# A change to a kernel

A Trainium2 kernel in raw Bass. Each change is traced through the code before it is run; then its result is given, and at the end why.

## The inputs

From the reference program:

~~~python
kernel_name = 'mk_conv_preact_d4_conv_nchw64_r2_ce2bee'
~~~

The reference program's inputs, by name, type and shape:

~~~text
x: float32 [4, 32, 96, 96]
L0_conv_w_qkv: float32 [96, 32]
L0_conv_rel_h: float32 [1, 14, 1, 4]
L0_conv_rel_w: float32 [1, 1, 14, 4]
L1_conv_offset_w: float32 [18, 32, 3, 3]
L1_conv_offset_b: float32 [18]
L1_conv_mask_w: float32 [9, 32, 3, 3]
L1_conv_mask_b: float32 [9]
L1_conv_dcn_w: float32 [32, 32, 3, 3]
L2_conv_w1: float32 [32, 32, 16, 16, 2]
L2_conv_w2: float32 [32, 32, 16, 16, 2]
L2_conv_lin1_w: float32 [1024, 128]
L2_conv_lin1_b: float32 [128]
L2_conv_lin2_w: float32 [128, 32]
L2_conv_lin2_b: float32 [32]
L3_conv_w_hidden: float32 [192, 32, 1, 1]
L3_conv_b_hidden: float32 [192]
L3_conv_w_dw: float32 [192, 1, 3, 3]
L3_conv_b_dw: float32 [192]
L3_conv_w_out: float32 [32, 64, 1, 1]
L3_conv_b_out: float32 [32]
~~~

## The kernel

This version passes the check below. Parts that the changes do not touch are left out, as marked.

~~~python
from contextlib import ExitStack, contextmanager
import numpy as np
import concourse.bass as bass
from concourse import mybir
F=mybir.dt.float32; ALU=mybir.AluOpType; ACT=mybir.ActivationFunctionType; AX=mybir.AxisListType
B, C, H, W = 4, 32, 96, 96
P = B * C
NPIX = H * W
ds = bass.ds
XPARTS = 6
@contextmanager
def when(eng, flag):
    if flag is None:
        yield
# ... lines 15 to 20 stand in the diff
        stats = ctx.enter_context(nc.sbuf_tensor(name + "_stats", [P, 18, 6], F))
        agg = ctx.enter_context(nc.sbuf_tensor(name + "_agg", [P, 8], F))
        var_ready = ctx.enter_context(nc.semaphore(name + "_var_ready"))
        root_ready = ctx.enter_context(nc.semaphore(name + "_root_ready"))
        step_done = ctx.enter_context(nc.semaphore(name + "_step_done"))
        x_in = [ctx.enter_context(nc.semaphore(name + f"_x_in{k}")) for k in range(XPARTS if x_dram is not None else 0)]
        if loads:
            const_in = ctx.enter_context(nc.semaphore(name + "_const_in"))
        if blocks:
            zeros_done = ctx.enter_context(nc.semaphore(name + "_zeros_done"))
        block = ctx.enter_context(nc.Block())
        mean, var, std, rstd, t = (agg[:, k:k + 1] for k in range(5))
        @block.gpsimd
        def _(pool):
            with when(pool, far):
                if zeroed is not None:
                    nc.gpsimd.memset(zeroed, 0.0).then_inc(zeros_done, 1)
                nc.gpsimd.memset(xpad[:, 0:pad, :], 0.0)
                nc.gpsimd.memset(xpad[:, H + pad:, :], 0.0)
                nc.gpsimd.memset(xpad[:, pad:H + pad, 0:pad], 0.0)
                nc.gpsimd.memset(xpad[:, pad:H + pad, W + pad:wide], 0.0)
        @block.sync
        def _(sp):
            with when(sp, far):
                if x_dram is not None:
                    for k in range(XPARTS):
                        part = slice(k * NPIX // XPARTS, (k + 1) * NPIX // XPARTS)
                        sp.dma_start(x_sb[:, part], x_dram[:, part]).then_inc(x_in[k], 16)
                for to, source in loads:
                    sp.dma_start(to, source).then_inc(const_in, 16)
                if blocks:
                    sp.wait_ge(zeros_done, 1)
                for to, source in blocks:
                    sp.dma_start(to, source).then_inc(const_in, 16)
                if len(loads) + len(blocks) > 0:
                    sp.wait_ge(const_in, 16 * (len(loads) + len(blocks)))
        @block.vector
        def _(dve):
            with when(dve, far):
                for k in range(18):
                    if x_dram is not None and k % (18 // XPARTS) == 0:
                        dve.wait_ge(x_in[k // (18 // XPARTS)], 16)
                    nc.vector.bn_stats(stats[:, k, :], x_sb[:, k * 512:(k + 1) * 512]).then_inc(step_done, 1)
                dve.wait_ge(step_done, 18)
# ... lines 65 to 78 left out
                nc.vector.tensor_scalar(xpad[:, pad:H + pad, pad:W + pad],
                                        x_sb[:, :].rearrange("p (h w) -> p h w", h=H),
                                        mean, rstd, ALU.subtract, ALU.mult)
        @block.scalar
        def _(act):
            with when(act, far):
                act.wait_ge(var_ready, 1)
                nc.scalar.activation(std, var, ACT.Sqrt).then_inc(root_ready, 1)
BLK, HALO, HEADS = 8, 3, 4
D = C // HEADS
WIN = BLK + 2 * HALO
NK = WIN * WIN
HK = NK // 2
NWIN = (H // BLK) * (W // BLK)
Q64 = BLK * BLK
VROWS = -(-(H + 2 * HALO) ** 2 // (4 * P)) * 4 * P
def wait(eng, s, w, k, c):
    if isinstance(w, int):
        if k * w + c > 0:
            eng.wait_ge(s, k * w + c)
    else:
        eng.wait_ge(s, w * k + c)
NROW = W // BLK
HALFROW = NROW // 2
ROWPART = BLK * W // 2
PARTS = NPIX // ROWPART
VSRING = 4
AHEAD = 3
def stage_attention(nc, x_dram, x_sb, rowstats, wqkvT, rel, halves, headmask, ident_d, q_dram, v_dram):
    PADDED = H + 2 * HALO
    VGROUP = 4 * P
    NVG = -(-PADDED * PADDED // VGROUP)
    XROWS = -(-NVG * VGROUP // PADDED)
    with ExitStack() as outer:
        sb = lambda n, s, dt=F: outer.enter_context(nc.sbuf_tensor("at_" + n, s, dt))
        xp = sb("xp", [P, XROWS, PADDED])
        kp = sb("kp", [P, PADDED, PADDED])
        wbd = sb("wbd", [P, 3, P])
        relc = sb("relc", [P, WIN])
        relhw = sb("relhw", [P, WIN, WIN])
        half = sb("half", [P, 2])
        hm = sb("hm", [P, HEADS])
        ident = sb("ident", [P, P])
        stage_norm(nc, "gn0", x_sb, xp, HALO, x_dram=x_dram,
                   loads=((relc[:, :], rel), (half[:, :], halves), (hm[:, :], headmask), (ident[:, :], ident_d)),
                   zeroed=wbd[:, :, :], blocks=[(wbd[C * b:C * b + C, :, C * b:C * b + C], wqkvT) for b in range(B)])
        with ExitStack() as ctx:
            sem = lambda n: ctx.enter_context(nc.semaphore("ap_" + n))
            ps = [ctx.enter_context(nc.psum_tensor(f"ap_ps{i}", [P, 512], F)) for i in range(4)]
            vps = [ctx.enter_context(nc.psum_tensor(f"ap_vps{i}", [P, 512], F)) for i in range(2)]
            vrow = [ctx.enter_context(nc.sbuf_tensor(f"ap_vrow{i}", [P, 4, P], F)) for i in range(2)]
            qrow = [ctx.enter_context(nc.sbuf_tensor(f"ap_qrow{i}", [P, NROW, Q64], F)) for i in range(2)]
            keys_done, keys_out, queries_done, queries_out = sem("keys_done"), sem("keys_out"), sem("queries_done"), sem("queries_out")
            stored = [sem("stored0"), sem("stored1")]
            values_done, values_out = sem("values_done"), sem("values_out")
            block = ctx.enter_context(nc.Block())
            KROWS = PADDED // 3
            @block.sync
            def _(sp):
                with sp.Fori(0, NROW // 2) as i:
                    for s in range(2):
                        sp.wait_ge(queries_out, i * 4 + (2 * s + 2))
                        sp.dma_start(q_dram[:, ds(i * 2 + s, 1), :, :].rearrange("p y x q -> p (y x) q"), qrow[s][:, :, :]).then_inc(stored[s], 16)
                for g in range(NVG):
                    sp.wait_ge(values_out, g + 1)
                    sp.dma_start(v_dram[g * VGROUP:(g + 1) * VGROUP, :].rearrange("(a p) c -> p a c", a=4), vrow[g % 2][:, :, :]).then_inc(stored[g % 2], 16)
                for s in range(2):
                    sp.wait_ge(stored[s], 16 * (NROW // 2 + (NVG + 1 - s) // 2))
            @block.vector
            def _(dve):
                nc.vector.tensor_scalar(relhw[:, :, :], relc[:, :].unsqueeze(2).broadcast_to([P, WIN, WIN]),
                                        half[:, 0:1], None, ALU.mult).then_inc(keys_out, 1)
                dve.wait_ge(keys_out, 1)
                nc.vector.scalar_tensor_tensor(relhw[:, :, :], relc[:, :].unsqueeze(1).broadcast_to([P, WIN, WIN]),
                                               half[:, 1:2], relhw[:, :, :], ALU.mult, ALU.add)
                with dve.Fori(0, KROWS // 2) as i:
                    for s in range(2):
                        dve.wait_ge(keys_done, i * 2 + s + 1)
                        nc.vector.tensor_copy(kp[:, ds(i * 6 + 3 * s, 3), :],
                                              ps[s][:, 0:3 * PADDED].rearrange("p (r c) -> p r c", r=3)).then_inc(keys_out, 1)
            @block.scalar
            def _(act):
                def half_row(i, r, h, j):
                    act.wait_ge(queries_done, i * 4 + (2 * r + h + 1))
                    if h == 0 and j is not None:
                        wait(act, stored[r], j, 16, 0)
                    nc.scalar.activation(qrow[r][:, :, 32 * h:32 * h + 32].rearrange("p x (r c) -> p x r c", r=4),
                                         ps[2 + h][:, 0:4 * W].rearrange("p (r x c) -> p x r c", r=4, x=NROW),
                                         ACT.Copy, scale=D ** -0.5).then_inc(queries_out, 1)
                for r in range(2):
                    for h in range(2):
                        half_row(0, r, h, None)
                with act.Fori(1, NROW // 2) as i:
                    for r in range(2):
                        for h in range(2):
                            half_row(i, r, h, i)
                for g in range(NVG):
                    act.wait_ge(values_done, g + 1)
                    if g >= 2:
                        act.wait_ge(stored[g % 2], 16 * (NROW // 2 + g // 2))
                    nc.scalar.copy(vrow[g % 2][:, :, :].rearrange("p a c -> p (a c)"), vps[g % 2][:, :]).then_inc(values_out, 1)
            @block.tensor
            def _(pe):
                def key_rows(i, s):
                    wait(pe, keys_out, i, 2, s)
                    nc.tensor.matmul(ps[s][:, 0:3 * PADDED], wbd[:, 1, :], xp[:, ds(i * 6 + 3 * s, 3), :],
                                     start=True, stop=True).then_inc(keys_done, 1)
                def query_rows(i, s):
                    wait(pe, queries_out, i, 2, s - 1)
                    nc.tensor.matmul(ps[2 + s][:, 0:4 * W], wbd[:, 0, :],
                                     xp[:, ds(i * 8 + (HALO + 4 * s), 4), HALO:HALO + W],
                                     start=True, stop=True).then_inc(queries_done, 1)
                def both(i):
                    for s in range(2):
                        key_rows(i, s)
                        query_rows(i, s)
                both(0)
                with pe.Fori(1, NROW) as i:
                    both(i)
                with pe.Fori(NROW, KROWS // 2) as i:
                    for s in range(2):
                        key_rows(i, s)
                pixels = xp[:, :, :].rearrange("p r c -> p (r c)")
                for g in range(NVG):
                    if g >= 2:
                        pe.wait_ge(values_out, g - 1)
                    for a in range(4):
# ... lines 206 to 211 stand in the diff
            qhalf = [sbc(f"qhalf{i}", [P, HALFROW, Q64]) for i in range(2)]
            kw = [sbc(f"kw{i}", [P, NK]) for i in range(2)]
            qw = [sbc(f"qw{i}", [P, HEADS, Q64]) for i in range(2)]
            vs = [sbc(f"vs{i}", [HK, 2, P]) for i in range(VSRING)]
            nmx = [sbc(f"nmx{i}", [P, B, 2]) for i in range(2)]
            sums = [sbc(f"sums{i}", [P, B, 2]) for i in range(2)]
            rs = [sbc(f"rs{i}", [P, B, 2]) for i in range(2)]
            probs = [[sbc(f"probs{i}_{p}", [P, 2, 2, NK]) for p in range(2)] for i in range(2)]
            pts = [[sbc(f"pts{i}_{p}", [HK, 2, 2, 2, 2, Q64]) for p in range(2)] for i in range(2)]
            sc = [ctx.enter_context(nc.psum_tensor(f"at_sc{p}", [P, 2, 512], F)) for p in range(2)]
            pt = [ctx.enter_context(nc.psum_tensor(f"at_pt{i}", [P, 512], F)) for i in range(2)]
            ov = [ctx.enter_context(nc.psum_tensor(f"at_ov{i}", [P, 512], F)) for i in range(2)]
            scores_ready, max_ready, exp_done, inv_ready = sem("scores_ready"), sem("max_ready"), sem("exp_done"), sem("inv_ready")
            normed, pt_ready, even_ready, odd_ready = sem("normed"), sem("pt_ready"), sem("even_ready"), sem("odd_ready")
            pv_done, keys_ready, res_step = sem("pv_done"), sem("keys_ready"), sem("res_step")
            q_loaded = [sem("q_loaded0"), sem("q_loaded1")]
            v_loaded = [sem("v_loaded0"), sem("v_loaded1")]
            block = ctx.enter_context(nc.Block())
            def there(w):
                return not isinstance(w, int) or 0 <= w < NWIN
            def rows(eng, step):
                for w in range(-AHEAD, 0):
                    step(w, 0, w)
                for x in range(NROW):
                    step(x, 0, x)
                with eng.Fori(1, NROW - 1) as gy:
                    for x in range(NROW):
                        step(gy * NROW + x, gy, x)
                for x in range(NROW):
                    step((NROW - 1) * NROW + x, NROW - 1, x)
                step(NWIN, NROW - 1, NROW)
                step(NWIN + 1, NROW - 1, NROW + 1)
            def corner(gy, x):
                over = x // NROW
                return gy * BLK + over * BLK, (x - over * NROW) * BLK
            @block.sync
            def _(sp):
                def queries(y, h):
                    if y >= 1:
                        sp.wait_ge(keys_ready, 2 * (NROW * (y - 1) + HALFROW * (h + 1)))
                    sp.dma_start(qhalf[h][:, :, :], q_dram[:, y, HALFROW * h:HALFROW * h + HALFROW, :].rearrange("p x q -> p (x q)")
                                 ).then_inc(q_loaded[h], 16)
                def values(w):
# ... lines 255 to 298 left out
            def _(dve):
# ... lines 300 to 314 left out
                def residual(w, gy, x, heads):
                    y0, x0 = corner(gy, x)
                    xv = x_sb[:, :].rearrange("p (h w) -> p h w", h=H)[:, ds(y0, BLK), ds(x0, 2 * BLK)]
                    for h in heads:
# ... lines 319 to 322 left out
                        nc.vector.scalar_tensor_tensor(
                            xv, ov[x // 2 % 2][:, 2 * Q64 * h:2 * Q64 * h + 2 * Q64].rearrange("p (r n) -> p r n", r=BLK),
                            hm[:, h:h + 1], xv, ALU.mult, ALU.add).then_inc(res_step, 1)
                def moments(row, h):
                    wait(dve, res_step, row, HEADS * NROW // 2, HEADS * NROW // 2)
                    nc.vector.bn_stats(rowstats[:, ds(row * 2 + h, 1), :].rearrange("p a n -> p (a n)"), x_sb[:, ds(row * (BLK * W) + h * ROWPART, ROWPART)])
# ... lines 329 to 381 left out
            def _(pe):
# ... lines 383 to 396 left out
                def transposed(w, p, s):
                    if p == 0:
                        may_transpose(w, 0)
                    for b in range(2):
                        for c in range(2):
                            for j in range(2):
                                if p == 0:
                                    o = P * (2 * c + j)
                                    mm = nc.tensor.transpose(pt[b][0:HK, o:o + P], probs[s][p][:, b, j, HK * c:HK * c + HK], ident[:, :])
                                for h in range(2 * p):
                                    o, r = Q64 * (4 * b + 2 * c + j), slice(Q64 * h, Q64 * h + Q64)
                                    mm = nc.tensor.transpose(pt[h][0:HK, o:o + Q64], probs[s][p][r, b, j, HK * c:HK * c + HK], ident[r, r])
                    mm.then_inc(pt_ready, 1)
                def weigh(w, g, i, c, following):
                    s = i % 2
                    if c == 0:
                        wait(pe, v_loaded[s], g, 16 * VSRING, 32 * (i // 2 + 1))
                        if i % 2 == 0:
                            wait(pe, res_step, w, HEADS // 2, -HEADS)
                        if following is not None:
                            may_transpose(following, 1)
                        else:
                            wait(pe, even_ready, w, 2, 2)
                            wait(pe, odd_ready, w, 2, 2)
                    for b in range(B):
                        mm = nc.tensor.matmul(ov[i // 2 % 2][C * b:C * b + C, :].rearrange("p (m n c) -> p m n c", n=2, c=BLK)[:, :, s, :], vs[i % VSRING][:, c, C * b:C * b + C],
                                              pts[s][b // 2][:, b % 2, c, :, :, :].rearrange("p j h q -> p (j h q)"), start=(c == 0), stop=(c == 1))
                    if c == 1:
                        mm.then_inc(pv_done, 1)
                def step(w, g, i):
                    s = i % 2
                    if there(w):
                        transposed(w, 0, s)
                    if there(w + 2):
                        scores(w + 2, 0, s)
                    if there(w + (-1)):
                        weigh(w + (-1), g, i - 1, 0, w if there(w) else None)
                    elif there(w):
                        may_transpose(w, 1)
                    if there(w):
                        transposed(w, 1, s)
                    if there(w + 2):
                        scores(w + 2, 1, s)
# ... lines 440 to 445 stand in the diff
                        step(g * VSRING + i, g, i)
                for w in range(NWIN - VSRING, NWIN + 1):
                    step(w, w // VSRING, w % VSRING)
def host_consts():
    p = np.arange(P)
    return dict(
        halves=np.stack([(p % D < D // 2), (p % D >= D // 2)], 1).astype(np.float32),
        headmask=((p % C)[:, None] // D == np.arange(HEADS)[None]).astype(np.float32),
        ident=np.eye(P, dtype=np.float32))
I32 = mybir.dt.int32
U32 = mybir.dt.uint32
TAPS = 9
TR = 8
NSTRIP, TPS = H // TR, TR * W // P
UNITS = TPS * B
EDGE = 2
TY, TX = H + 2 * EDGE, 112
TROWS = TY - 1
ENTRY = 4 * C
GROWS = 9
RING = 4
def stage_deform_far(nc, x_sb, convw, biasr, coord, base_ix, dcn, ident_d, xn_d, table, x_save, far):
    with ExitStack() as ctx:
        restored = ctx.enter_context(nc.semaphore("df_restored"))
        block = ctx.enter_context(nc.Block())
        @block.sync
        def _(sp):
            with when(sp, far):
                sp.dma_start(x_sb[:, :], x_save).then_inc(restored, 16)
                sp.wait_ge(restored, 16)
    LOADS = 16 * 3 * B
    with ExitStack() as outer:
        sb = lambda n, s, dt=F: outer.enter_context(nc.sbuf_tensor("df_" + n, s, dt))
        ident = sb("ident", [P, P])
        wc = sb("wc", [3 * C, 3, 27])
        wd = sb("wd", [P, TAPS, C])
        base = sb("base", [P, UNITS, 2, TAPS])
        bias = sb("bias", [P, 27])
        ixb = sb("ixb", [P, UNITS, TAPS])
        with ExitStack() as ctx:
            xp = ctx.enter_context(nc.sbuf_tensor("df_xp", [P, TY, TX], F))
            stage_norm(nc, "gnf", x_sb, xp, EDGE, far)
            sem = lambda n: ctx.enter_context(nc.semaphore("dt_" + n))
            rows = [ctx.enter_context(nc.sbuf_tensor(f"dt_rows{i}", [P, GROWS + 1, TX], F)) for i in range(2)]
            stage = [ctx.enter_context(nc.sbuf_tensor(f"dt_stage{i}", [TX, GROWS, B, 2, C], F)) for i in range(2)]
            zeros = ctx.enter_context(nc.sbuf_tensor("dt_zeros", [1, 64], F))
            ps = [ctx.enter_context(nc.psum_tensor(f"dt_ps{i}", [P, 4, 512], F)) for i in range(2)]
# ... lines 493 to 531 left out
            def _(act):
                with when(act, far):
# ... lines 534 to 536 left out
                    def put(g, s, j):
# ... lines 538 to 540 left out
                        nc.scalar.copy(stage[s][:, :, :, 0, :],
                                       ps[s][0:TX, :, :].rearrange("p k n -> p (k n)")[:, 0:GROWS * P].rearrange("p (y b c) -> p y b c", y=GROWS, b=B)).then_inc(staged, 1)
# ... lines 543 to 554 left out
            def _(dve):
                with when(dve, far):
                    def put(g, s, j):
# ... lines 558 to 560 left out
                        nc.vector.tensor_copy(stage[s][:, :, :, 1, :],
                                              ps[s][0:TX, :, :].rearrange("p k n -> p (k n)")[:, P:(GROWS + 1) * P].rearrange("p (y b c) -> p y b c", y=GROWS, b=B)).then_inc(lower, 1)
# ... lines 563 to 569 left out
            def _(pe):
                with when(pe, far):
                    pe.wait_ge(loaded, 16 * 6)
                    def turn(g, s):
                        wait(pe, rows_ready, g, 1, 1)
                        wait(pe, staged, g, 1, -1)
                        for y in range(GROWS + 1):
                            o = y * P
                            mm = nc.tensor.transpose(ps[s][0:TX, o // 512, o % 512:o % 512 + P], rows[s][:, y, :], ident[:, :])
# ... lines 579 to 585 left out
        with ExitStack() as ctx:
            sem = lambda n: ctx.enter_context(nc.semaphore("df_" + n))
            sbc = lambda n, s, dt=F: ctx.enter_context(nc.sbuf_tensor("df_" + n, s, dt))
            psum = lambda n, s: ctx.enter_context(nc.psum_tensor("df_" + n, s, F))
# ... lines 590 to 705 left out
            def _(dve):
                with when(dve, far):
# ... lines 708 to 752 left out
                    def residual(s, t):
                        wait(dve, mixed, s, UNITS, B * t + B)
                        xv = x_sb[:, ds(s * (TR * W) + P * t, P)]
# ... lines 756 to 840 left out
def stage_deform_near(nc, x_sb, rowstats, convw, convb, sel, bars, dcn, shifts, caps, ident_d, pixels, map_d, corner_d, x_save, far):
    with ExitStack() as ctx:
        sb = lambda n, s, dt=F: ctx.enter_context(nc.sbuf_tensor("dn_" + n, s, dt))
        sem = lambda n: ctx.enter_context(nc.semaphore("dn_" + n))
        psum = lambda n, s: ctx.enter_context(nc.psum_tensor("dn_" + n, s, F))
# ... lines 846 to 892 left out
        def _(sp):
# ... lines 894 to 936 left out
            def save(t):
                if t >= 1:
                    sp.wait_ge(saved, 16 * t)
                sp.dma_start(x_save[:, t * DPX:(t + 1) * DPX], x_sb[:, t * DPX:(t + 1) * DPX]).then_inc(saved, 16)
# ... lines 941 to 1199 left out
        def _(dve):
            def normalise(g):
# ... lines 1202 to 1208 left out
                else:
                    nc.vector.tensor_scalar(ring[:, first:first + DR, EDGE:EDGE + W], x_sb[:, DPX * g:DPX * (g + 1)].rearrange("p (h w) -> p h w", h=DR),
# ... lines 1211 to 1231 left out
            def residual(t):
                dve.wait_ge(contracted, t + 1)
                dve.wait_ge(saved, 16 * (t + 1))
                for h in range(2):
                    xv = x_sb[:, t * DPX:t * DPX + DPX].rearrange("p (r k h c) -> p h k r c", r=DR, k=NBLK, h=2)[:, h, :, :, :]
                    half = ops[:, DPX // 2 * h:DPX // 2 * (h + 1)].rearrange("p (k r c) -> p k r c", k=NBLK, r=DR)
                    nc.vector.tensor_tensor(xv, xv, half, ALU.add).then_inc(added, 1)
            def moments(t):
                dve.wait_ge(added, 2 * t + 2)
                nc.vector.bn_stats(rowstats[:, t, :], x_sb[:, t * DPX:t * DPX + DPX])
# ... lines 1242 to 1333 left out
def stage_fourier(nc, x_sb, rowstats, far, fw_d, fh_d, ch_d, ih_d, iw_d, w1, w2, lin1, b1, lin2, b2, ident_d):
    with ExitStack() as outer:
        sb = lambda n, s, dt=F: outer.enter_context(nc.sbuf_tensor("fo_" + n, s, dt))
# ... lines 1337 to 1354 left out
        with ExitStack() as ctx:
            sem = lambda n: ctx.enter_context(nc.semaphore("ff_" + n))
            sbc = lambda n, s, dt=F: ctx.enter_context(nc.sbuf_tensor("ff_" + n, s, dt))
            psum = lambda n, s: ctx.enter_context(nc.psum_tensor("ff_" + n, s, F))
# ... lines 1359 to 1362 left out
            yps = [psum(f"yps{i}", [P, 512]) for i in range(2)]
# ... lines 1364 to 1391 left out
            def _(dve):
                with when(dve, far):
                    for k in range(PARTS):
                        nc.vector.bn_stats(rowstats[:, k, :], x_sb[:, k * ROWPART:(k + 1) * ROWPART]).then_inc(redone, 1)
# ... lines 1396 to 1405 left out
                dve.wait_ge(step, 4)
                nc.vector.tensor_scalar(t, t, -0.5, 1.5, ALU.mult, ALU.add).then_inc(step, 1)
                dve.wait_ge(step, 5)
                nc.vector.tensor_tensor(rstd, rstd, t, ALU.mult).then_inc(step, 1)
                dve.wait_ge(step, 6)
                def normalise(g, s):
                    wait(dve, turned, g, 1, -1)
                    nc.vector.tensor_scalar(rows[s][:, :, :].rearrange("p r c -> p (r c)"), x_sb[:, ds(g * (LRows * W), LRows * W)],
                                            mean, rstd, ALU.subtract, ALU.mult).then_inc(rows_ready, 1)
                def keep(g, s):
                    wait(dve, turned, g, 1, 1)
                    wait(dve, y_done, g, 1, -1)
                    nc.vector.tensor_copy(xt[s][:, :, :].rearrange("p r n -> p (r n)"), tps[s][0:W, :, :].rearrange("p k n -> p (k n)")).then_inc(xt_ready, 1)
                normalise(0, 0)
                normalise(1, 1)
                keep(0, 0)
                normalise(2, 0)
                keep(1, 1)
                with dve.Fori(1, G8 // 2 - 1) as h:
                    normalise(h * 2 + 1, 1)
                    keep(h * 2, 0)
                    normalise(h * 2 + 2, 0)
                    keep(h * 2 + 1, 1)
                normalise(G8 - 1, 1)
                keep(G8 - 2, 0)
                keep(G8 - 1, 1)
                for q in range(FW // 4):
                    dve.wait_ge(yturned, q + 1)
                    nc.vector.tensor_copy(yt[:, 4 * q:4 * q + 4, :].rearrange("p f n -> p (f n)"), tps[q % 2][0:H, 0, :]).then_inc(yt_sb, 1)
            @block.scalar
            def _(act):
                act.wait_ge(var_ready, 1)
                nc.scalar.activation(std, var, ACT.Sqrt).then_inc(root_ready, 1)
                def keep(g, s):
                    wait(act, y_done, g, 1, 1)
                    nc.scalar.copy(y[:, :, ds(g * LRows, LRows)], yps[s][:, 0:LRows * FW].rearrange("p (r f) -> p f r", r=LRows)).then_inc(y_sb, 1)
                with act.Fori(0, G8 // 2) as h:
                    keep(h * 2, 0)
                    keep(h * 2 + 1, 1)
                for k in range(2):
                    act.wait_ge(z_done, k + 1)
                    nc.scalar.copy(z[:, :, 8 * k:8 * k + 8, :], zps[k][:, :].rearrange("p (y k r) -> p k y r", y=8, r=2)).then_inc(z_sb, 1)
                act.wait_ge(z_done, 3)
# ... lines 1449 to 1454 stand in the diff
                    wait(pe, xt_ready, g, 1, -1)
                    for r in range(LRows):
                        mm = nc.tensor.transpose(tps[s][0:W, r // 4, P * (r % 4):P * (r % 4) + P], rows[s][:, r, :], ident[:, :])
                    mm.then_inc(turned, 1)
                def along_width(g, s):
                    wait(pe, xt_ready, g, 1, 1)
                    wait(pe, y_sb, g, 1, -1)
                    for r in range(LRows):
                        mm = nc.tensor.matmul(yps[s][:, FW * r:FW * r + FW], xt[s][:, r, :], fw[:, :], start=True, stop=True)
                    mm.then_inc(y_done, 1)
                turn(0, 0)
                turn(1, 1)
                along_width(0, 0)
                turn(2, 0)
                along_width(1, 1)
                with pe.Fori(1, G8 // 2 - 1) as h:
                    turn(h * 2 + 1, 1)
                    along_width(h * 2, 0)
                    turn(h * 2 + 2, 0)
                    along_width(h * 2 + 1, 1)
                turn(G8 - 1, 1)
                along_width(G8 - 2, 0)
                along_width(G8 - 1, 1)
                pe.wait_ge(y_sb, G8)
                for q in range(FW // 4):
                    if q == 0:
                        pe.wait_ge(xt_ready, G8)
                    if q >= 2:
                        pe.wait_ge(yt_sb, q - 1)
                    for f in range(4):
                        mm = nc.tensor.transpose(tps[q % 2][0:H, 0, P * f:P * f + P], y[:, 4 * q + f, :], ident[:, :])
                    mm.then_inc(yturned, 1)
                for k in range(KY):
                    pe.wait_ge(yt_sb, (2 * k + 1) // 4 + 1)
                    for part in range(2):
                        mm = nc.tensor.matmul(zps[k // 8][:, 64 * (k % 8):64 * (k % 8) + 64], yt[:, 2 * k + part, :], fh[:, part, :],
                                              start=(part == 0), stop=(part == 1))
                    if k % 8 == 7:
                        mm.then_inc(z_done, 1)
                pe.wait_ge(yt_sb, FW // 4)
                for k in range(M2):
                    for part in range(2):
                        mm = nc.tensor.matmul(yps[0][:, 8 * k:8 * k + 8], yt[:, 2 * KY + M2 * part + k, :], ch[:, part, :],
                                              start=(part == 0), stop=(part == 1))
                mm.then_inc(z_done, 1)
        with ExitStack() as ctx:
            sem = lambda n: ctx.enter_context(nc.semaphore("fb_" + n))
            sbc = lambda n, s, dt=F: ctx.enter_context(nc.sbuf_tensor("fb_" + n, s, dt))
            psum = lambda n, s: ctx.enter_context(nc.psum_tensor("fb_" + n, s, F))
# ... lines 1504 to 1512 left out
            hps = psum("hps", [P, 512])
# ... lines 1514 to 1534 left out
            def _(act):
# ... lines 1536 to 1544 left out
                nc.scalar.activation(hb[:, :], hps[:, 0:B], ACT.Gelu, bias=b1s[:, 0:1]).then_inc(h_ready, 1)
# ... lines 1546 to 1557 left out
            def _(dve):
# ... lines 1559 to 1564 left out
                        nc.vector.tensor_copy(to[:, 0], v).then_inc(zstaged, 1)
                        nc.vector.tensor_scalar(to[:, 1, :, :, 0], v[:, :, :, 1], -1.0, None, ALU.mult).then_inc(zstaged, 1)
                        nc.vector.tensor_copy(to[:, 1, :, :, 1], v[:, :, :, 0]).then_inc(zstaged, 1)
                def keep(k, s):
                    wait(dve, mixed, k, 1, 1)
                    for q in range(NG):
                        nc.vector.tensor_copy(o[:, :, q, ds(k, 1), :].rearrange("p b k (y r) -> p (b k) y r", r=2),
                                              mps[s][0:C, :].rearrange("p (y q b r) -> p q b y r", y=KY, q=NG, r=2)[:, q]).then_inc(o_sb, 1)
                dve.wait_ge(zeroed, 2)
                stage(0, 0)
                stage(1, 1)
                keep(0, 0)
                with dve.Fori(0, GX // 2 - 1) as h:
                    stage(h * 2 + 2, 0)
                    keep(h * 2 + 1, 1)
                    stage(h * 2 + 3, 1)
                    keep(h * 2 + 2, 0)
                keep(GX - 1, 1)
                dve.wait_ge(c_done, 1)
                nc.vector.tensor_tensor(corr[:, :], cps[:, 0:1], b2s[:, :], ALU.add).then_inc(c_ready, 1)
                for q in range(KY // 4):
                    dve.wait_ge(oturned, q + 1)
                    nc.vector.tensor_copy(ot[:, 4 * q:4 * q + 4, :].rearrange("p y n -> p (y n)"), tps[q % 2][0:2 * KX, :]).then_inc(ot_sb, 1)
                dve.wait_ge(c_ready, 1)
                def moments(q):
                    dve.wait_ge(added, q + 1)
                    nc.vector.bn_stats(rowstats[:, q, :], x_sb[:, ROWPART * q:ROWPART * (q + 1)])
                for q in range(H // 4):
                    dve.wait_ge(back, q + 1)
                    xv = x_sb[:, 4 * W * q:4 * W * q + 4 * W]
                    nc.vector.scalar_tensor_tensor(xv, ops[q % 2][:, 0:4 * W], corr[:, 0:1], xv, ALU.add, ALU.add).then_inc(added, 1)
                    if q >= 1:
                        moments(q - 1)
                moments(H // 4 - 1)
            @block.tensor
            def _(pe):
                def mix(k, s):
                    wait(pe, staged, k, 1, 1)
                    wait(pe, zstaged, k, 3 * NG, 3 * NG)
                    wait(pe, o_sb, k, NG, -NG)
                    pe.sem_inc(mix_begun, 1)
                    for m in range(KY):
                        for part in range(2):
# ... lines 1608 to 1613 stand in the diff
                    mix(h * 2, 0)
                    mix(h * 2 + 1, 1)
                for j in range(2 * M1 * M2):
                    mm = nc.tensor.matmul(hps[:, 0:B], l1w[:, j, :], fl[:, :, j], start=(j == 0), stop=(j == 2 * M1 * M2 - 1))
                mm.then_inc(h_done, 1)
                pe.wait_ge(h_ready, 1)
                for b in range(B):
                    mm = nc.tensor.matmul(cps[C * b:C * b + C, 0:1], l2w[:, :], hb[:, b:b + 1], start=True, stop=True)
                mm.then_inc(c_done, 1)
                pe.wait_ge(sorted_, 1)
                for q in range(KY // 4):
                    if q >= 2:
                        pe.wait_ge(ot_sb, q - 1)
                    for j in range(4):
                        mm = nc.tensor.transpose(tps[q % 2][0:2 * KX, P * j:P * j + P], z2[:, 4 * q + j, :, :].rearrange("p r k -> p (r k)"), ident[:, :])
                    mm.then_inc(oturned, 1)
                for q in range(KY // 2):
                    pe.wait_ge(ot_sb, q // 2 + 1)
                    if q >= 2:
                        pe.wait_ge(g_sb, q - 1)
                    for j in range(2):
                        mm = nc.tensor.matmul(ops[q % 2][:, 2 * H * j:2 * H * j + 2 * H], ot[:, 2 * q + j, :], ih[:, :], start=True, stop=True)
                    mm.then_inc(g_done, 1)
                pe.wait_ge(g_sb, KY // 2)
                pe.wait_ge(ot_sb, KY // 4)
                def turn(q):
                    if q >= 2:
                        pe.wait_ge(gt_sb, q - 1)
                    nc.tensor.transpose(tps[q % 2][:, 0:P], g[:, 4 * q:4 * q + 4, :, :].rearrange("p h y r -> p (h y r)"), ident[:, :]).then_inc(gturned, 1)
                def along_width(q):
                    pe.wait_ge(gt_sb, q + 1)
                    if q >= 2:
                        pe.wait_ge(added, q - 1)
                    nc.tensor.matmul(ops[q % 2][:, 0:4 * W], gt[q % 2][:, 0, :], iw[:, :, :].rearrange("p a w -> p (a w)"), start=True, stop=True).then_inc(back, 1)
                turn(0)
                for q in range(H // 4):
                    if q + 1 < H // 4:
                        turn(q + 1)
                    along_width(q)
def host_l2():
    f8 = np.float64
    def cft(n, f):
        L, M = 4, 8
# ... lines 1657 to 1711 left out
def stage_fftconv(nc, x_sb, rowstats, whid, wdw, bdw, wout, bout, ones_d, dft_d, out):
    with ExitStack() as outer:
        sb = lambda n, s, dt=F: outer.enter_context(nc.sbuf_tensor("fc_" + n, s, dt))
# ... lines 1715 to 1723 left out
        with ExitStack() as ctx:
            sem = lambda n: ctx.enter_context(nc.semaphore("fc_" + n))
            sbc = lambda n, s, dt=F: ctx.enter_context(nc.sbuf_tensor("fc_" + n, s, dt))
            psum = lambda n, s: ctx.enter_context(nc.psum_tensor("fc_" + n, s, F))
# ... lines 1728 to 1737 left out
            vps = psum("vps", [P, 512])
# ... lines 1739 to 1756 left out
            def _(sp):
# ... lines 1758 to 1771 left out
                def store(s, i, n, first, last):
                    wait(sp, x_done, s, 2, 2)
                    sp.dma_start(out[:, ds(s * STRIP, STRIP)], x_sb[:, ds(s * STRIP, STRIP)]).then_inc(stored, 16)
# ... lines 1775 to 1812 left out
            def _(act):
# ... lines 1814 to 1818 left out
                def values(s, v):
# ... lines 1820 to 1822 left out
                    nc.scalar.copy(vsb[:, v % 2, HALF * (v // 2):HALF * (v // 2) + HALF], vps[:, 0:HALF]).then_inc(v_sb, 1)
# ... lines 1824 to 1839 left out
            def _(dve):
# ... lines 1841 to 1860 left out
                def residual(s, h):
                    wait(dve, out_done, s, 2, h + 1)
                    xv = x_sb[:, ds(s * STRIP + HALF * h, HALF)]
                    nc.vector.scalar_tensor_tensor(xv, ops[:, 0:HALF], bo[:, 0:1], xv, ALU.add, ALU.add).then_inc(x_done, 1)
                def normalise(k):
                    nc.vector.tensor_scalar(xp[:, TR * k + 1:TR * k + TR + 1, 1:W + 1], x_sb[:, STRIP * k:STRIP * (k + 1)].rearrange("p (h w) -> p h w", h=TR),
# ... lines 1867 to 1910 left out
            def _(pe):
# ... lines 1912 to 1928 left out
                def values(s, i, v, then=None):
                    h, a = v // 2, v % 2
                    wait(pe, v_sb, s, 4, v)
                    for b in range(2):
                        for dy in range(3):
                            if then is not None and (b, dy) == (1, 2):
                                may_forward(s, then)
                            mm = nc.tensor.matmul(vps[HID * b:HID * b + HID, 0:HALF], wk[:, dy, 2 * HID:3 * HID],
# ... lines 1937 to 1944 left out
                                o, px = slice(HID * part, HID * part + HID), slice(HID * q, HID * q + HID)
                                mm = nc.tensor.matmul(fps[o, q, :].rearrange("p (b n) -> p b n", b=B)[:, :, HID * k:HID * k + HID], dft[px, 2 * k + part, px],
                                                      qk[m][px, :, HID * k:HID * k + HID], start=True, stop=True)
                    mm.then_inc(spec_done, 1)
                def back(s, j):
                    m = j % 2
                    wait(pe, comb_done, s, 2 * NPP, 2 * j + 2)
                    wait(pe, vo_done, s, NPP, j - 1)
                    for a in range(2):
                        mm = nc.tensor.matmul(ips[m][:, P * a:P * a + P], spo[m][:, 2 * a:2 * a + 2, :].rearrange("p b n -> p (b n)"),
                                              dft[:, 4, :], start=True, stop=True)
                    mm.then_inc(back_done, 1)
                def merge(s, h):
                    wait(pe, vo_done, s, NPP, 3 * h + 3)
                    if isinstance(s, int) and s == 0 and h == 0:
                        pe.wait_ge(wo_in, 16 * B)
                    wait(pe, x_done, s, 2, h)
                    for a in range(2):
                        mm = nc.tensor.matmul(ops[:, 0:HALF], wo[:, a, :], vo[:, a, HALF * h:HALF * h + HALF], start=(a == 0), stop=(a == 1))
                    mm.then_inc(out_done, 1)
                def body(s, i, n, first, last):
                    project(s, i, n, 0)
                    if not first:
                        back(s + (-1), NPP - 2)
                    project(s, i, n, 1)
                    if not first:
                        back(s + (-1), NPP - 1)
                    values(s, i, 0, then=0)
                    forward(s, 0)
                    if not first:
                        merge(s + (-1), 1)
                    values(s, i, 1)
                    for j in range(2, NPP):
                        project(s, i, n, j, then=j - 1)
                        forward(s, j - 1)
                        if j >= 3:
                            back(s, j - 3)
                    values(s, i, 2, then=NPP - 1)
                    forward(s, NPP - 1)
                    back(s, NPP - 3)
                    values(s, i, 3)
                    merge(s, 0)
                    if last:
# ... lines 1988 to 1993 stand in the diff
def host_l3(wh, bh, wd, bdw, wo, bo):
    wh, wd = wh.reshape(192, C), wd.reshape(192, 3, 3)
    whid = np.concatenate([np.tile(wh.T, (3, 1)), np.tile(bh, (3, 1))], 0)
    t = wd.transpose(2, 1, 0)
    wdw = np.concatenate([np.repeat(t, C, 0), t], 0)
    bd = np.zeros((KS, 192), np.float32)
    bd[3 * C + 1] = bdw
    wout = wo.reshape(C, HID).T
    ones = np.zeros((3, B, H + 2, W), np.float32)
    ones[:, :, 1:H + 1] = 1
    ones[0, :, :, 0] = 0
    ones[2, :, :, W - 1] = 0
    r, c = np.arange(64) // 8, np.arange(64) % 8
    th = 2 * np.pi * (r[:, None] * r[None] + c[:, None] * c[None]) / 8
    z = np.zeros((5, P, P))
    for q in range(2):
        s = slice(64 * q, 64 * q + 64)
        z[0, s, s] = np.cos(th) + np.sin(th)
        z[1, s, s] = np.cos(th) - np.sin(th)
        z[2, s, s] = np.cos(th)
        z[3, s, s] = np.sin(th)
        z[4, s, s] = (np.cos(th) + np.sin(th)) / 64
    return dict(whid=whid, wdw=wdw, bdw=bd, wout=wout, bout=np.tile(bo, 4)[:, None], ones=ones.reshape(3, B, -1),
                dft=np.ascontiguousarray(z.transpose(1, 0, 2)).astype(np.float32))
def program(nc, a, out):
    dram = lambda n, s, dt=F: nc.dram_tensor(n, s, dt, kind="Internal").ap()
    with ExitStack() as ctx:
        x_sb = ctx.enter_context(nc.sbuf_tensor("x_sb", [P, NPIX], F))
        rowstats = ctx.enter_context(nc.sbuf_tensor("rowstats", [P, PARTS, 6], F))
        far = ctx.enter_context(nc.sbuf_tensor("far", [1, 1], I32))[:, :]
        stage_attention(nc, a["x"], x_sb, rowstats, a["wqkvT"], a["rel"], a["halves"], a["headmask"], a["ident"],
                        dram("attention_queries", [P, NROW, NROW, Q64]), dram("attention_values", [VROWS, P]))
        x_save = dram("deform_save", [P, NPIX])
        stage_deform_near(nc, x_sb, rowstats, a["near_convw"], a["near_convb"], a["near_sel"], a["near_bars"], a["dcn"], a["near_shifts"], a["near_caps"],
                          a["ident"], dram("near_pixels", [PROWS, REACH, PBLK, P]), dram("near_maps", [2, 2, B, 3 * TAPS, DPX // 2]),
                          dram("near_corners", [2, NROWS, 6 * DPX], F16), x_save, far)
        stage_deform_far(nc, x_sb, a["convw"], a["bias"], a["coord"], a["ixb"], a["dcn"], a["ident"],
                         dram("deform_image", [P, TY, TY]), dram("deform_table", [1 + B * TROWS * TX, ENTRY]), x_save, far)
        stage_fourier(nc, x_sb, rowstats, far, a["fw"], a["fh"], a["ch"], a["ih"], a["iw"], a["w1"], a["w2"],
                      a["lin1"], a["b1"], a["lin2"], a["b2"], a["ident"])
        stage_fftconv(nc, x_sb, rowstats, a["whid"], a["wdw"], a["bdw"], a["wout"], a["bout"], a["ones"], a["dft"], out)
def kernel(**inputs):
    import concourse.bacc as bacc
    from concourse.bass_utils import run_bass_kernel_spmd
# ... lines 2038 to 2051 left out
    out = nc.dram_tensor("out", [P, NPIX], F, kind="ExternalOutput").ap()
# ... lines 2053 to 2055 left out
~~~

## The check

Each version is built for the chip and then run in the instruction-level simulator with its race detector on. The run must end, and the outputs must be finite and agree with the reference within bounds. A version can fail by a data race, a semaphore race, a deadlock, NaN or inf, wrong values, a read of memory that it has not written, or a refusal by the build. The simulator fills memory that was never written with NaN and refuses most reads of bytes that still belong to an earlier tile.

## Change 1, to the kernel above

~~~diff
--- before.py
+++ after.py
@@ -15,6 +15,9 @@
     else:
         with eng.If(eng.value_load(flag, min_val=0, max_val=1) > 0):
             yield
+def keep_warm(nc, bank, tile, n):
+    for _ in range(n):
+        nc.tensor.matmul(bank[:, 0:512], tile[:, 0:P], tile[:, 0:512], start=True, stop=True)
 def stage_norm(nc, name, x_sb, xpad, pad, far=None, x_dram=None, loads=(), zeroed=None, blocks=()):
     wide = xpad.shape[2]
     with ExitStack() as ctx:
@@ -206,6 +209,7 @@
                         o = g * VGROUP + a * P
                         mm = nc.tensor.matmul(vps[g % 2][:, P * a:P * a + P], pixels[:, o:o + P], wbd[:, 2, :], start=True, stop=True)
                     mm.then_inc(values_done, 1)
+                keep_warm(nc, ps[0], x_sb, 5)
         with ExitStack() as ctx:
             sem = lambda n: ctx.enter_context(nc.semaphore("at_" + n))
             sbc = lambda n, s, dt=F: ctx.enter_context(nc.sbuf_tensor("at_" + n, s, dt))
@@ -440,6 +444,7 @@
                     if there(w + (-1)):
                         weigh(w + (-1), g, i - 1, 1, None)
                 for w in range(-2, 2 * VSRING):
+                    keep_warm(nc, ov[1], x_sb, {-2: 3, -1: 3, 0: 2}.get(w, 0))
                     step(w, w // VSRING, w % VSRING)
                 with pe.Fori(2, NWIN // VSRING - 1) as g:
                     for i in range(VSRING):
@@ -1449,6 +1454,7 @@
                 nc.scalar.copy(flat[:, :, :, :], yps[0][:, 0:2 * M1 * M2].rearrange("p (b a r) -> p a b r", b=M2, r=2)).then_inc(z_sb, 1)
             @block.tensor
             def _(pe):
+                keep_warm(nc, yps[0], x_sb, 10)
                 pe.wait_ge(loaded_first, 64)
                 def turn(g, s):
                     wait(pe, rows_ready, g, 1, 1)
@@ -1608,6 +1614,7 @@
                             mm = nc.tensor.matmul(mps[s][0:C, ZM * m:ZM * m + ZM], wst[s][:, :, m, part],
                                                   zst[s][:, part, m, :, :, :], start=(part == 0), stop=(part == 1))
                     mm.then_inc(mixed, 1)
+                keep_warm(nc, hps, x_sb, 10)
                 mix(0, 0)
                 mix(1, 1)
                 with pe.Fori(1, GX // 2) as h:
@@ -1988,6 +1995,7 @@
                         back(s, NPP - 2)
                         back(s, NPP - 1)
                         merge(s, 1)
+                keep_warm(nc, vps, x_sb, 12)
                 pe.wait_ge(const_in, 80)
                 pe.wait_ge(zeros_done, 5)
                 strips(pe, body)
~~~

### Trace

1. Hunks in order.
   - Hunk 1 adds `keep_warm`: n fp32 matmuls, `tile[:, 0:P]` stationary, `tile[:, 0:512]` moving, into `bank[:, 0:512]`. It has no wait and no increment.
   - Hunk 2: five into `ps[0]` at the end of the first attention PE stream, reading `x_sb`.
   - Hunk 3: 3, 3 and 2 into `ov[1]` before steps w = -2, -1, 0.
   - Hunk 4: ten into `yps[0]`, before `loaded_first`.
   - Hunk 5: ten into `hps`, before `mix(0, 0)`.
   - Hunk 6: twelve into `vps`, before `const_in`.

2. Operands. `x_sb` is [P, 9216] fp32. The stationary is 128x128 and the moving operand is 128x512. The output is 512 fp32, which is 2048 bytes, exactly one bank; the Trainium skill's PSUM page gives that as the limit for one matmul. Every target is declared `[P, 512]`. `start=True, stop=True` makes each one overwrite. The form is legal.

3. Is `x_sb` written before the first read, in hunk 2? `stage_norm` loads it in six parts. The vector stream waits on `x_in[k]` at 16 for each part, and that block closes before the "ap_" block opens. In the "ap_" block no printed stream writes `x_sb`. The read is covered.

4. Who else touches `ps[0]` in that block? PE writes it in `key_rows(i, 0)`. DVE reads it in `tensor_copy(kp[...], ps[s][:, 0:3 * PADDED]...)`, 306 columns, incrementing `keys_out`. Queries use `ps[2 + s]` and values use `vps`.

5. `keys_out` by numbers. The relhw op makes it 1, and copy n = 2i+s then makes it n+2. PADDED = 102, KROWS = 34, so i runs 0 to 16.
   - First trip, `key_rows(0, 0)` waits for 0, so no wait is emitted; `key_rows(0, 1)` waits for 1.
   - Middle trip, `key_rows(8, 0)` waits for 16, which is copy 14, the previous reader of `ps[0]`. That protects the bank.
   - Last trip, `key_rows(16, 0)` waits for 32 (copy 30) and `key_rows(16, 1)` waits for 33 (copy 31).
   The last read of `ps[0]` is copy 32, which brings `keys_out` to 34. PE never waits for 34 or more.

6. Could another wait cover copy 32 before hunk 2's matmuls? After the key loop PE runs NVG = ceil(10404/512) = 21 value groups. Their only wait is `pe.wait_ge(values_out, g - 1)`, reaching 19 at g = 20. `values_out` comes from ACT, which waits on `values_done`, `stored` and `queries_done`. `stored` comes from SP's DMAs, issued after `queries_out` and `values_out`. None of these chains passes through DVE after copy 32; no printed wait outside PE and DVE names `keys_out` at all.

7. So DVE's copy 32, released by `keys_done` at 33, reads `ps[0][:, 0:306]` while the first added matmul writes `ps[0][:, 0:512]` on PE with no ordering edge. The 21 value groups make it likely that the copy ends sooner in time, but elapsed time is not a semaphore. The skill's PSUM page says two engines in one bank and quadrant at once collide and that the hardware does not arbitrate.

8. Hunk 3. Is `ov[1]` in use at w = -2 to 0? `weigh` picks `ov[i // 2 % 2]`, so `ov[1]` is first written for window 2, later on the same PE queue. `residual` on DVE reads `ov` and writes `x_sb` for finished windows, whose `pv_done` follows all eight added matmuls; the wait in lines 319 to 322 is left out. The skill's TensorE page states that matmuls complete in program order. No conflict is visible.

9. Hunk 4. `yps[0]` is first used by `along_width(0, 0)` later on PE, and ACT reads it after `y_done`. DVE only reads `x_sb` in the printed lines of this block. This closes.

10. Hunk 5. `hps` is next written by the `l1w` group with `start=(j == 0)`, and ACT's Gelu read depends on that group through `h_done`, its wait being in left-out lines. `x_sb` is written only after `dve.wait_ge(back, q + 1)`, and `back` is incremented by PE matmuls long after these ten. Ordered.

11. Hunk 6. `vps` is next written by `values(s, ...)`, with ACT's copy after it. `x_sb` is updated in `residual` after `wait(dve, out_done, s, 2, h + 1)`, which PE raises later. Ordered in the printed lines.

12. Weighing: five of the six additions are the earliest PE work in their bank. The one at the tail of the key/value block is not: the final `ps[0]` evacuation has no edge to it. Values would probably remain right, since the copy normally finishes first, so a race report is the expected first failure.

Verdict before the run: it fails with a data race (chance of passing: 10 in 100).

### Result

The version failed with a data race.

~~~text
PsumBankConflict: PSUM bank conflict (core 0): PE WRITE(ap_ps0) and the earlier DVE READ(ap_ps0) both use PSUM bank 0, partitions 0-31, and nothing orders them: the earlier instruction is DVE instruction #61 and engine PE is only synchronized with DVE instructions through #60.
Prior Instruction I-227 : DVE TensorCopy out=[dt.float32@at_kp_set:R[DVE_tmp_234][[10404, 128], [1, 306]]] in=[dt.float32@ap_ps0_set:[[512, 128], [1, 306]]]  update:S[ap_keys_out]++1
Current Instruction I-550 :  PE Matmult out=[dt.float32@ap_ps0_set:[[512, 128], [1, 512]]] in=[dt.float32@x_sb_set:[[9216, 128], [1, 512]], dt.float32@x_sb_set:[[9216, 128], [1, 128]]] start_tensor_calc=True stop_tensor_calc=True tile_size=(128, 128) tile_position=(0, 0) 
~~~

## Trying a fix

Steps 5 to 7 found this fault. DVE instruction #61, `I-227`, is copy 32 reading 306 columns of `ap_ps0`; `I-550` is the added matmul writing 512. PE's last wait, for 33, reaches only copy 31, #60. A wait for every copy is missing.

~~~diff
--- before.py
+++ after.py
@@ -210,4 +210,5 @@
                         mm = nc.tensor.matmul(vps[g % 2][:, P * a:P * a + P], pixels[:, o:o + P], wbd[:, 2, :], start=True, stop=True)
                     mm.then_inc(values_done, 1)
+                pe.wait_ge(keys_out, KROWS + 1)
                 keep_warm(nc, ps[0], x_sb, 5)
         with ExitStack() as ctx:
~~~

One relhw increment and 34 copies take `keys_out` to 35, which is `KROWS + 1`. Waiting for 35 orders copy 32 before the first added write and leaves no increment uncounted. The copies need only `keys_done`, which PE has already raised, so no deadlock follows. The other five additions precede their banks' printed uses; a conflict hidden in left-out lines is the remaining risk, and a small one. Chance of passing: 90 in 100.

The patched version passed the check.

The run confirms that the wait for 35 suffices in the simulator; the patched version was not run on a chip. The patch cures the fault and keeps all the filler. "A wait for every copy is missing" overstates it: by the code 34 would do, though it was not run, since copy 33 reads `ps[1]`. Its increment, which a wait for 34 does not count, is ordered after the ones counted and so would not race. Waiting for 35 orders copy 33 as well, which the fault does not need. "PE's last wait, for 33" is its last wait on `keys_out`; its waits on `values_out` come later and do not cover the copies. "The other five additions" should be four. Their left-out lines were not checked by eye.

## Why change 1 failed

The rule is in the Trainium skill's PSUM page: two engines may not touch one bank and quadrant unordered.

In the kernel before the change, no PE write to `ps[0]` in this block follows `key_rows(16, 0)`, whose own wait covers the previous reader of that bank.

On a chip the page says overlap raises an error and corrupts reads, with no arbitration. The delay of the value groups makes overlap improbable, but nothing excludes it; not run.

The trace in hindsight. The forecast before the change was run was right. Steps 5 to 7 decided it.

Step 12 is false where it counts "five of the six additions": it should read four of five, since `keep_warm` is called at five places and the other hunk only defines it.

Steps 8, 10 and 11 rest partly on left-out waits; step 11's "Ordered in the printed lines" claims too much, since ACT's wait before its copy out of `vps` is likely in lines 1820 to 1822, which are left out. Step 12's "Values would probably remain right" is a guess about timing, not run.

The message settles the doubt over `ps[0]`. The patched version keeps the other four calls unchanged, and the simulator accepted them together.

To carry over. When matmuls are appended to a PE stream, check that a wait, direct or through other engines, orders them after the last access by another engine to the bank and quadrants they write. Loop waits that lag one use behind leave the final read uncovered.
